# A change to a kernel

A Trainium2 kernel in raw Bass. Each change is traced through the code before it is run; then its result is given, and at the end why.

## The inputs

The reference program's inputs, by name, type and shape:

~~~text
L0_attn_x: float32 [4, 512, 128]
L0_attn_W_in: float32 [128, 512]
L0_attn_conv_w: float32 [256, 1, 4]
L0_attn_conv_b: float32 [256]
L0_attn_W_x: float32 [256, 40]
L0_attn_W_dt: float32 [8, 256]
L0_attn_b_dt: float32 [256]
L0_attn_A_log: float32 [256, 16]
L0_attn_D: float32 [256]
L0_attn_W_out: float32 [256, 128]
L0_ffn_gate_w: float32 [128, 32]
L0_ffn_gate_bias: float32 [32]
L0_ffn_shared_gate_w: float32 [128, 256]
L0_ffn_shared_down_w: float32 [128, 128]
L0_ffn_expert_gate_w: float32 [32, 128, 128]
L0_ffn_expert_down_w: float32 [32, 64, 128]
L1_attn_wq: float32 [128, 128]
L1_attn_wk: float32 [128, 128]
L1_attn_wv: float32 [128, 128]
L1_attn_wo: float32 [128, 128]
L1_attn_Aq: float32 [128, 8]
L1_attn_Bq: float32 [8, 128]
L1_attn_Av: float32 [128, 8]
L1_attn_Bv: float32 [8, 128]
L1_ffn_w_gate: int32 [384, 128]
L1_ffn_w_up: int32 [384, 128]
L1_ffn_w_down: int32 [128, 384]
~~~

## The kernel

This version passes the check below. Parts that the changes do not touch are left out, as marked.

~~~python
from contextlib import ExitStack
import numpy as np
import concourse.bass as bass
from concourse import mybir
F32 = mybir.dt.float32
BF16 = mybir.dt.bfloat16
I32 = mybir.dt.int32
U32 = mybir.dt.uint32
ALU = mybir.AluOpType
ACT = mybir.ActivationFunctionType
AX_X = mybir.AxisListType.X
P = 128
BATCH, SEQ = 4, 512
TILES = BATCH * SEQ // P
TPB = SEQ // P
HALVES = 2
STATES = 16
TAPS = 4
PAD = TAPS - 1
DT_RANK = 8
BC = 2 * STATES
PARTS = 3
EXPERTS, TOPK, EH = 32, 4, 64
PAIRS = EXPERTS // 2
SHARED = PAIRS
EPS = 1e-5
# ... lines 27 to 32 stand in the diff
HIDDEN, HID_CHUNKS = 384, 3
LORA_R, LORA_SCALE = 8, 32.0 / 8.0
QUANT = 1.0 / 127.0
N_STORES = 6
QUADS = 4
PERIODS = 16
W_SLOTS, REP_SLOTS = 4, 3
SCALE = float(DH) ** -0.5
def prepare(nc, D, T, ctx):
    sb = lambda n, s, d=F32: ctx.enter_context(nc.sbuf_tensor(n, s, d))
    sem = lambda n: ctx.enter_context(nc.semaphore(n))
    bank = ctx.enter_context(nc.psum_tensor("bank0", [P, 8, 512], F32))
    XI, RES, BCB, Z = 0, 2, 5, 6
    TURN, LOGITS = 4, 5
    logits = bank[:, LOGITS, :]
    COMB = 4
    stats = sb("stats", [P, TILES, 6])
    mean_var = sb("mean_var", [P, TILES, 2])
    std = sb("std", [P, TILES])
# ... lines 52 to 69 left out
    conv_b = sb("conv_b", [P, HALVES])
    LOW = BC
    W_x = sb("W_x", [P, HALVES, LOW + DT_RANK])
    W_dt = sb("W_dt", [LOW + DT_RANK, HALVES * P])
    b_dt = sb("b_dt", [P, HALVES])
    skip = sb("skip", [P, HALVES])
# ... lines 76 to 83 left out
    xtm, xnP, A = T["xtm"], T["xnP"], T["A"]
    u, sres, low = T["u"], T["sres"], T["low"]
    x_in = [sem(f"x_in{g}") for g in range(BATCH)]
    ident_in, small_in, win_in, proj_in = sem("ident_in"), sem("small_in"), sem("win_in"), sem("proj_in")
    eps_set, pads_set, a_ready, a_neg, tap_ready = (sem(n) for n in ("eps_set", "pads_set", "a_ready", "a_neg", "tap_ready"))
    stat_done, aggr_done, std_done, rstd_done, xn_ready, turned, xnT_ready = (sem(n) for n in (
        "stat_done", "aggr_done", "std_done", "rstd_done", "xn_ready", "turned", "xnT_ready"))
    logits_ready, scores_ready, top_done, route, comb_done, comb_turned, comb_ready = (sem(n) for n in (
        "logits_ready", "scores_ready", "top_done", "route", "comb_done", "comb_turned", "comb_ready"))
    xi_ready, res_ready, u_ready, sres_ready, low_kept, low_ready, z_ready = (sem(n) for n in (
        "xi_ready", "res_ready", "u_ready", "sres_ready", "low_kept", "low_ready", "z_ready"))
    conv_step, conv_ready, conv0_ready, u0_ready = (sem(n) for n in ("conv_step", "conv_ready", "conv0_ready",
                                                                     "u0_ready"))
    abs_done, expz_done, softlog_ready, zpos_done, delta_ready, skip_ready = (
        sem(n) for n in ("abs_done", "expz_done", "softlog_ready", "zpos_done", "delta_ready", "skip_ready"))
    du_ready = sem("du_ready")
# ... lines 100 to 108 left out
    def _(sp):
# ... lines 110 to 112 left out
        sp.dma_start(T["ident"][:], D["ident"]).then_inc(ident_in, 16)
        load_x(1)
        sp.dma_start(W_in[:], D["W_in"]).then_inc(win_in, 16)
        sp.dma_start(taps[:], D["taps"]).then_inc(win_in, 16)
        load_x(2)
        load_x(3)
        for dst, name in proj:
            sp.dma_start(dst, D[name]).then_inc(proj_in, 16)
        for dst, src in T["expert_loads"]:
            sp.dma_start(dst, src).then_inc(T["experts_in"], 16)
# ... lines 123 to 130 left out
        for dst, src in T["w1_loads"]:
            sp.dma_start(dst, src).then_inc(T["w1_in"], 16)
# ... lines 133 to 159 left out
    def _(pool):
        nc.gpsimd.memset(eps[:], EPS).then_inc(eps_set, 1)
        nc.gpsimd.memset(xnP[:, :, 0:PAD], 0.0).then_inc(pads_set, 1)
        for dst, name in small:
            pool.dma_start(dst[:], D[name]).then_inc(small_in, 16)
        pool.wait_ge(proj_in, 16 * n_proj)
        pool.wait_ge(ident_in, 16)
        for k in range(HALVES):
            nc.gpsimd.tensor_tensor(T["skip_diag"][:, k, :], T["ident"][:], skip[:, k:k + 1].to_broadcast([P, P]),
                                    ALU.mult).then_inc(skip_ready, 1)
        pool.wait_ge(skip_ready, HALVES)
    @block.scalar
    def _(act):
# ... lines 173 to 178 left out
        def keep_xnT(b):
            act.wait_ge(turned, b + 1)
            nc.scalar.copy(xnP[:, b, PAD:], bank[:, TURN + b, :]).then_inc(xnT_ready, 1)
        def gates(b):
# ... lines 183 to 185 left out
            nc.scalar.activation(sres[:, b], bank[:, RES:RES + 2, :], ACT.Silu).then_inc(sres_ready, 1)
# ... lines 187 to 237 left out
    def _(dve):
# ... lines 239 to 245 left out
        def normalise(b):
# ... lines 247 to 250 left out
            for n in range(b * TPB, (b + 1) * TPB):
                last = nc.vector.tensor_scalar(xn[:, n, :], xtm[:, n, :], mean_var[:, n, 0:1], rstd[:, n:n + 1],
                                               ALU.subtract, ALU.mult)
            last.then_inc(xn_ready, 1)
# ... lines 255 to 264 left out
        def convolve(b):
# ... lines 266 to 269 left out
            nc.vector.tensor_scalar(conv[:], xi, tap_columns[:, TAPS - 1:TAPS], None, ALU.mult).then_inc(conv_step, 1)
# ... lines 271 to 312 left out
        nc.vector.tensor_tensor(scores[:], scores[:], hit[:, 0], ALU.mult).then_inc(route, 1)
# ... lines 314 to 319 left out
        nc.vector.tensor_tensor(comb[:].rearrange("p n b e -> p b n e"), by_batch(scores[:]),
                                by_batch(winv[:].unsqueeze(2).to_broadcast([P, TILES, EXPERTS])),
                                ALU.mult).then_inc(comb_done, 1)
        for b in range(3, BATCH):
            convolve(b)
        def finish(b):
# ... lines 326 to 329 left out
            nc.vector.tensor_tensor(du[b], delta[b], u[:, b], ALU.mult).then_inc(du_ready, 1)
# ... lines 331 to 336 left out
        nc.vector.tensor_scalar(A[:], A[:], -1.0, None, ALU.mult).then_inc(a_neg, 1)
# ... lines 338 to 342 left out
    def _(pe):
        def turn(b):
            pe.wait_ge(xn_ready, b + 1)
            for n in range(TPB):
                last = nc.tensor.transpose(bank[:, TURN + b, n * P:(n + 1) * P], xn[:, b * TPB + n, :], T["ident"][:])
            last.then_inc(turned, 1)
        def in_proj(b, first):
# ... lines 350 to 355 left out
            for tap in range(TAPS):
                mm = nc.tensor.matmul(bank[:, XI, :], W_tap[:, tap, :], xnP[:, b, tap:tap + SEQ],
                                      start=(tap == 0), stop=(tap == TAPS - 1))
            mm.then_inc(conv0_ready, 1)
            if not first:
                pe.wait_ge(sres_ready, b)
            for k in range(HALVES):
                mm = nc.tensor.matmul(bank[:, RES + k, :], W_in[:, (2 + k) * P:(3 + k) * P], xnP[:, b, PAD:],
                                      start=True, stop=True)
            mm.then_inc(res_ready, 1)
        def b_and_c(b, first):
# ... lines 367 to 369 left out
            for k in range(HALVES):
                mm = nc.tensor.matmul(bank[0:LOW + DT_RANK, BCB, :], W_x[:, k, :], u[:, b, k, :],
                                      start=(k == 0), stop=(k == 1))
            mm.then_inc(low_ready, 1)
        def z(b):
# ... lines 375 to 377 left out
            for k in range(HALVES):
                mm = nc.tensor.matmul(bank[:, Z + k, :], W_dt[LOW:, k * P:(k + 1) * P], low[LOW:, b, :],
                                      start=True, stop=True)
            mm.then_inc(z_ready, 1)
# ... lines 382 to 392 left out
        for n in range(TILES):
            cols = slice(PAD + (n % TPB) * P, PAD + (n % TPB + 1) * P)
            last = nc.tensor.matmul(logits[:, n * EXPERTS:(n + 1) * EXPERTS], xnP[:, n // TPB, cols], gate_w[:],
                                    start=True, stop=True)
        last.then_inc(logits_ready, 1)
# ... lines 398 to 406 left out
        for n in range(TPB):
            last = nc.tensor.transpose(bank[:, COMB, n * P:(n + 1) * P], comb[:, n, :, :].rearrange("p b e -> p (b e)"), T["ident"][:])
        last.then_inc(comb_turned, 1)
# ... lines 410 to 412 left out
def load_c(sp, T, b, q):
    src = T["c_dram"][b, 4 * q:4 * q + 4, :].unsqueeze(0).to_broadcast([32, 4, SEQ])
    sp.dma_start(T["c_rep"][:, q, :], src).then_inc(T["c_in"][q], 16)
def load_weights(sp, T, n):
    e = n // PERIODS * EXPERTS + n % PERIODS * 2
    src = T["comb_dram"][e:e + 2, :].unsqueeze(0).to_broadcast([EH, 2, SEQ])
    sp.dma_start(T["w_rep"][:, n % W_SLOTS, :], src).then_inc(T["w_in"][n % W_SLOTS], 16)
def rep_of(n):
    return n // 8 * 2 + n % 2
def load_rows(sp, T, r, name):
    b, half, gp, slot = r // 4, r // 2 % 2, r % 2, r % REP_SLOTS
    for g in range(2):
        rows = T[name + "_dram"][b, half, 64 * gp + 32 * g:64 * gp + 32 * g + 32, :]
        sp.dma_start(T[name + "_rep"][:, slot, g, :], rows.unsqueeze(1).to_broadcast([32, 4, SEQ])
                     ).then_inc(T[name + "_in"][slot], 16)
def mix(nc, T, ctx):
    sb = lambda n, s, d=F32: ctx.enter_context(nc.sbuf_tensor(n, s, d))
    sem = lambda n: ctx.enter_context(nc.semaphore(n))
    bank = ctx.enter_context(nc.psum_tensor("bank1", [P, 8, 512], F32))
    DBU, SUM, B_BANK, V_BANK, O_BANK, G_BANK = 0, 2, 3, 4, 5, 6
    xnP, A, u, sres, low = T["xnP"], T["A"], T["u"], T["sres"], T["low"]
    delta_rep, du_rep, c_rep, w_rep = T["delta_rep"], T["du_rep"], T["c_rep"], T["w_rep"]
    N, M = PERIODS, PERIODS + 1
    NN, NX = BATCH * PERIODS, BATCH * HALVES
    A_SLOTS, C_SLOTS, G_SLOTS = 6, 4, 5
    dA = sb("dA", [P, A_SLOTS, 2, SEQ])
    h = sb("h", [P, 2, 2, SEQ])
    hC = sb("hC", [P, C_SLOTS, 2, SEQ])
# ... lines 441 to 443 left out
    weighted = sb("weighted", [P, 2, SEQ])
    B_ready, g_ready, v_ready, down_done, sums_done = (sem(n) for n in (
        "B_ready", "g_ready", "v_ready", "down_done", "sums_done"))
# ... lines 447 to 452 stand in the diff
    def last_period(r):
        return r // 2 * 8 + 6 + r % 2
    @block.sync
    def _(sp):
# ... lines 457 to 460 left out
        def next_du(r):
            if REP_SLOTS <= r < 4 * BATCH:
                sp.wait_ge(dBu_done, last_period(r - REP_SLOTS) + 1)
# ... lines 464 to 466 left out
        for n in range(1, NN):
# ... lines 468 to 477 left out
            if n + W_SLOTS - 1 < NN:
# ... lines 479 to 481 left out
            if n >= 11 and past % 2 == 0 and past < 2 * QUADS and b + 1 < BATCH:
                sp.wait_ge(hC_done, b * N + 10 + past)
                load_c(sp, T, b + 1, past // 2)
    @block.tensor
    def _(pe):
# ... lines 487 to 489 left out
        def spread_b(n):
            if n >= NN:
                return
            if n > 0:
                pe.wait_ge(dBu_done, n)
            nc.tensor.matmul(bank[:, B_BANK, :], T["sel_b"][:, n % 8 // 2, :], low[0:STATES, n // N, :], start=True,
                             stop=True).then_inc(B_ready, 1)
        def gate(x):
# ... lines 498 to 500 left out
            if x >= 2:
                pe.wait_ge(silu_ready, x - 1)
# ... lines 503 to 512 left out
        def down(x):
# ... lines 514 to 516 left out
            if i < SHARED:
                pe.wait_ge(weighted_done, b * N + i + 1)
                src = weighted[:, i % 2, :]
            else:
                pe.wait_ge(hidden_done, x + 1)
                src = hidden_shared[:]
            w = T["down"][:, i, :] if i < SHARED else T["shared_down"][:]
            nc.tensor.matmul(bank[:, O_BANK, :], w, src, start=(i == 0), stop=(i == SHARED)).then_inc(down_done, 1)
        def sums(m):
            if m < 0:
                return
            x, q = m // QUADS, m % QUADS
            if q == 0:
                if x > 0:
# ... lines 531 to 537 stand in the diff
            mm.then_inc(sums_done, 1)
        spread_b(0)
        gate(0)
        value(0)
        for x in range(1, 4):
            gate(x)
        for n in range(NN):
# ... lines 545 to 559 left out
            if i >= 2:
                down(x - 2)
            elif b > 0:
                down(x - 3)
# ... lines 564 to 573 stand in the diff
            if n >= NN:
                return
            r = rep_of(n)
            act.wait_ge(T["delta_in"][r % REP_SLOTS], 32 * (r // REP_SLOTS + 1))
            if n >= A_SLOTS:
                act.wait_ge(scan_done, n - A_SLOTS + 1)
# ... lines 580 to 584 left out
        def silu(x):
# ... lines 586 to 590 left out
            nc.scalar.activation(silu_g[:, x % G_SLOTS, :], bank[:, G_BANK + x % 2, :], ACT.Silu).then_inc(silu_ready, 1)
        def keep_y(x):
            act.wait_ge(sums_done, QUADS * (x + 1))
            nc.scalar.copy(u[:, x // 2, x % 2, :], bank[:, SUM, :]).then_inc(y_kept, 1)
        def keep_out(b):
            act.wait_ge(down_done, M * (b + 1))
            nc.scalar.copy(xnP[:, b, PAD:], bank[:, O_BANK, :]).then_inc(out_kept, 1)
# ... lines 598 to 601 left out
        for n in range(NN):
# ... lines 603 to 614 left out
                silu(x + 4)
                if i == N - 1:
                    silu(x + 5)
            if n % 8 == 1 and n > 1:
# ... lines 619 to 625 stand in the diff
    def _(dve):
        def expert_hidden(x):
            b, i = x // M, x % M
            dve.wait_ge(v_ready, x + 1)
            dve.wait_ge(silu_ready, x + 1)
# ... lines 631 to 638 left out
            nc.vector.tensor_tensor(dst, silu_g[:, x % G_SLOTS, :], bank[:, V_BANK, :], ALU.mult).then_inc(hidden_done, 1)
# ... lines 640 to 642 left out
        for n in range(NN):
# ... lines 644 to 646 left out
            if n > 0:
                dve.wait_ge(scan_done, n)
            spread = bank[:, B_BANK, :].unsqueeze(1).to_broadcast([P, 2, SEQ])
            nc.vector.tensor_tensor(bank[:, DBU:DBU + 2, :], du_rep[:, r % REP_SLOTS], spread, ALU.mult
                                    ).then_inc(dBu_done, 1)
            if i == N - 1:
                expert_hidden(x)
            dve.wait_ge(dBu_done, n + 1)
            dve.wait_ge(dA_ready, n + 1)
            if n >= 2:
                dve.wait_ge(hC_done, n - 1)
# ... lines 658 to 663 stand in the diff
            pool.wait_ge(y_kept, x + 1)
            y = u[:, x // 2, x % 2, :]
# ... lines 666 to 677 stand in the diff
                pool.wait_ge(down_done, unit(n - 2) + 1)
            nc.gpsimd.tensor_tensor(weighted[:, i % 2, :], hidden[:, i % 2, :], w_rep[:, n % W_SLOTS, :],
# ... lines 680 to 687 stand in the diff
        src = T[name][b].rearrange("h r c t -> h (r c) t")
        src = src[GH * g:GH * (g + 1)].rearrange("h r t -> r h t")
        sp.dma_start(rows[QK0:QK1, g, :, :], src).then_inc(T["stack_in"][g], 16)
def layer1(nc, D, T, out, ctx):
# ... lines 692 to 699 stand in the diff
    C, NX = HID_CHUNKS, BATCH * HID_CHUNKS
    NQ = TPB
    PCOLS = sum(SEQ - j * P for j in range(NQ))
    first = [sum(SEQ - i * P for i in range(j)) for j in range(NQ + 1)]
    G, NT = GROUPS, BATCH * GROUPS
    v_all = sb("v_all", [P, TILES, P])
    v_aug = sb("v_aug", [P, 2, TPB, GH, 32])
    q_rows, k_rows, q_free = T["q_rows"], T["k_rows"], T["q_free"]
    qk_parts = sb("qk_parts", [P, 2, 2, PARTS, SEQ], BF16)
    mixed = sb("mixed", [P, 2, SEQ])
    w_int = sb("w_int", [P, 3, HIDDEN], I32)
    w_ffn = sb("w_ffn", [P, 3, HIDDEN])
# ... lines 712 to 726 left out
    rowmax = sb("rowmax", [P, NQ, GH])
    negmax = sb("negmax", [P, NQ, GH])
    negrest = sb("negrest", [P, NQ, GH])
    neg_parts = sb("neg_parts", [P, 2, NQ, PARTS, GH], BF16)
    neg_t = sb("neg_t", [PARTS * GH, 2, SEQ], BF16)
    probs = sb("probs", [P, 2, GH, PCOLS])
    avT = sb("avT", [P, SEQ])
    inv_sum = sb("inv_sum", [P, NQ, GH])
    att = sb("att", [P, NQ, P])
    attT = sb("attT", [P, SEQ])
    result = sb("result", [P, NQ, P])
# ... lines 738 to 745 stand in the diff
        "hg_ready", "hv_ready", "silu1_ready", "hid_done", "down_ready", "x2_done"))
    rot_ready, rope_done, v_ready, v_kept, turn_step = (sem(n) for n in (
        "rot_ready", "rope_done", "v1_ready", "v_kept", "turn_step"))
    parts_ready = [sem(f"parts_ready{k}") for k in range(2)]
    parts_out = [sem(f"parts_out{b}") for b in range(BATCH)]
    stack_in = T["stack_in"]
    m_in = [sem(f"m_in{k}") for k in range(2)]
    s1_ready, max_done, neg_step, neg_ready, m_turned, neg_t_ready = (sem(n) for n in (
        "s1_ready", "max_done", "neg_step", "neg_ready", "m_turned", "neg_t_ready"))
    v_set, s2a_ready, s2b_ready, p_a, p_b, av_done, avT_ready, av_turned, inv_done, att_done = (sem(n) for n in (
        "v_set", "s2a_ready", "s2b_ready", "p_a", "p_b", "av_done", "avT_ready", "av_turned", "inv_done", "att_done"))
    att_turned, attT_ready, o_ready, result_ready, result_out = (sem(n) for n in (
        "att_turned", "attT_ready", "o_ready", "result_ready", "result_out"))
    chunks = ([(0, (0, 1, 2, 3)), (1, (0, 1)), (1, (2, 3))] + [(i, (hl,)) for i in (2, 3) for hl in range(GH)])
    NCH = len(chunks)
    EARLY = 2 * NCH
    out_dram = out.rearrange("b (n p) c -> b p n c", p=P)
    block = ctx.enter_context(nc.Block())
    def s1_bank(n):
        return S1 + (n % 2 if n < EARLY else (n - EARLY) % S1_BANKS)
    def s1_before(n):
        for k in range(n - 1, -1, -1):
            if s1_bank(k) == s1_bank(n):
# ... lines 769 to 780 stand in the diff
    def _(sp):
        sp.dma_start(cos[:], D["cos"]).then_inc(table_in, 16)
        sp.dma_start(sin[:], D["sin"]).then_inc(table_in, 16)
        sp.dma_start(w_int[:], D["w_ffn"]).then_inc(wint_in, 16)
        sp.dma_start(w_o[:], D["wo"]).then_inc(wo_in, 16)
        def store_parts(b):
# ... lines 787 to 791 left out
            for c, part, n in ((0, 0, 3), (3, 1, 2), (5, 2, 1)):
                dst = T["k_stack"][b, :, :, c:c + n, :].rearrange("h r c t -> (h r) c t")
                src = qk_parts[:, b % 2, 1, part:part + 1, :].to_broadcast([P, n, SEQ])
                sp.dma_start(dst, src).then_inc(parts_out[b], 16)
        def place_max(t):
            sp.wait_ge(neg_t_ready, t + 1)
            for rows in (q_rows, q_free):
                sp.dma_start(rows[QK1:QK2, t % G, :, :], neg_t[:, t % 2, :]).then_inc(m_in[t % 2], 16)
        def store(b):
            sp.wait_ge(result_ready, b + 1)
# ... lines 802 to 809 stand in the diff
            load_stack(sp, T, t)
        store_parts(1)
        store_parts(2)
        place_max(0)
        store_parts(3)
        for s in range(NT + 2):
            t = s + 3
            if G <= t < NT:
                if t % G == 0:
                    sp.wait_ge(parts_out[t // G], 16 * N_STORES)
                sp.wait_ge(s2b_ready, s * GH)
# ... lines 821 to 827 left out
    def _(pool):
# ... lines 829 to 833 left out
        def split(b, k):
            x, rest = rot_c[:, k, :], rot_s[:, k, :]
            hi, mid, low = (qk_parts[:, b % 2, k, m, :] for m in range(PARTS))
# ... lines 837 to 842 left out
            nc.gpsimd.tensor_copy(hi, x).then_inc(turn_step, 1)
            pool.wait_ge(turn_step, step + 2)
            nc.gpsimd.tensor_tensor(rest, x, hi, ALU.subtract).then_inc(turn_step, 1)
# ... lines 846 to 849 left out
        def gather(t):
            if t >= 2:
                pool.wait_ge(av_done, t - 1)
            b, g = t // G, t % G
            pool.wait_ge(v_kept, b + 1)
            for hl in range(GH):
                c = (GH * g + hl) * DH
# ... lines 857 to 861 left out
        for t in range(NT):
            gather(t)
        pool.wait_ge(v_set, NT)
    @block.tensor
# ... lines 866 to 874 stand in the diff
                pe.wait_ge(x1_ready, b)
            for n in range(TPB):
                mm = nc.tensor.transpose(bank[:, MIXED, n * P:(n + 1) * P], mixed[:, b % 2, n * P:(n + 1) * P],
                                         ident[:])
            mm.then_inc(mixed_turned, 1)
        def turn_xn(b):
# ... lines 881 to 885 left out
            for n in range(TPB):
                mm = nc.tensor.transpose(bank[:, XN[b % 2], n * P:(n + 1) * P], u[:, b, 0, n * P:(n + 1) * P], ident[:])
            mm.then_inc(turned, 1)
        def rotated(b, k):
            if b >= BATCH:
                return
# ... lines 892 to 898 stand in the diff
                mm = nc.tensor.matmul(bank[:, ROT_BANK + j, :], w[:], xnT[:, b, :], start=True, stop=True)
            mm.then_inc(rot_ready, 1)
        def gate(x):
            if x >= NX:
# ... lines 903 to 907 left out
            else:
                pe.wait_ge(silu_ready, x)
            nc.tensor.matmul(bank[:, HG_BANK, :], w_ffn[:, 0, m * P:(m + 1) * P], xnT[:, b, :],
# ... lines 911 to 919 stand in the diff
        def value(b):
            if b == 0:
                pe.wait_ge(mixed_ready, BATCH)
            else:
                pe.wait_ge(x2_done, b)
            for n in range(TPB):
                mm = nc.tensor.matmul(bank[:, VAL_BANK, n * P:(n + 1) * P], xnT[:, b, n * P:(n + 1) * P], w_v[:],
                                      start=True, stop=True)
            mm.then_inc(v_ready, 1)
        def down(b):
            pe.wait_ge(hid_done, (b + 1) * C)
            pe.wait_ge(v_kept, b + 1)
            for n in range(TPB):
                for m in range(C):
                    mm = nc.tensor.matmul(bank[:, X_BANK, n * P:(n + 1) * P], hid[:, m, n * P:(n + 1) * P],
                                          w_ffn[:, 2, m * P:(m + 1) * P], start=(m == 0), stop=(m == C - 1))
            mm.then_inc(down_ready, 1)
        def max_chunk(t, n):
            if t >= NT:
                return
            if n == 0:
                pe.wait_ge(stack_in[t % G], 48 * (t // G + 1))
            i, heads = chunks[n]
            done = t * NCH + n
            if done == 0:
                pe.wait_ge(x1_ready, BATCH)
                pe.wait_ge(xnT_ready, BATCH)
                pe.wait_ge(rows_in, 64)
            if done == EARLY:
                pe.wait_ge(silu_ready, NX)
# ... lines 950 to 954 left out
            for s, hl in enumerate(heads):
                for rows, lo, hi in ((q_free, 0, i * P), (q_rows, i * P, width)):
                    if lo < hi:
                        mm = nc.tensor.matmul(dst[:, s * width + lo:s * width + hi],
                                              rows[0:QK1, t % G, hl, i * P:(i + 1) * P],
                                              k_rows[0:QK1, t % G, hl, lo:hi], start=True, stop=True)
            mm.then_inc(s1_ready, 1)
        def early(b, k):
            for n in early_chunks(b, k):
                max_chunk(n // NCH, n % NCH)
        def turn_max(t):
# ... lines 966 to 974 left out
            if t > G and t % G == 2:
                pe.wait_ge(attT_ready, t // G)
            for i in range(NQ):
                src = neg_parts[:, t % 2, i].rearrange("p j h -> p (j h)")
                mm = nc.tensor.matmul(bank[0:PARTS * GH, M_BANK, i * P:(i + 1) * P], src, identb[:],
                                      start=True, stop=True)
            mm.then_inc(m_turned, 1)
        def scores(t, hl, half):
            if t >= NT:
                return
            h = t * GH + hl
            if hl == 0 and half == 0:
                pe.wait_ge(m_in[t % 2], 32 * (t // 2 + 1))
            if h > 0:
                pe.wait_ge((p_a, p_b)[half], h)
# ... lines 990 to 996 stand in the diff
                    if lo < hi:
                        mm = nc.tensor.matmul(bank[:, S2 + min(j, 2), at + lo - j * P:at + hi - j * P],
                                              k_rows[0:QK2, t % G, hl, j * P:(j + 1) * P],
                                              rows[0:QK2, t % G, hl, lo:hi], start=True, stop=True)
            mm.then_inc((s2a_ready, s2b_ready)[half], 1)
        def values(t, tiles):
            if not 0 <= t < NT:
                return
            if tiles[0] == 0:
                pe.wait_ge(v_set, t + 1)
# ... lines 1007 to 1013 stand in the diff
                    mm = nc.tensor.matmul(bank[32 * hl:32 * hl + 32, AV_BANK, j * P:SEQ], v_aug[:, t % 2, j, hl, :],
                                          probs[:, t % 2, hl, first[j]:first[j + 1]],
                                          start=(j == 0), stop=(j == NQ - 1))
            if tiles[-1] == NQ - 1:
                mm.then_inc(av_done, 1)
        def turn_values(t):
# ... lines 1020 to 1025 left out
            if t >= G and t % G == 0:
                pe.wait_ge(result_ready, t // G)
            for n in range(NQ):
                mm = nc.tensor.transpose(bank[:, T_BANK, n * P:(n + 1) * P], avT[:, n * P:(n + 1) * P], ident[:])
            mm.then_inc(av_turned, 1)
        def turn_att(b):
            pe.wait_ge(att_done, b * G + G)
            pe.wait_ge(neg_t_ready, min((b + 1) * G + 2, NT))
            for n in range(NQ):
                mm = nc.tensor.transpose(bank[:, M_BANK, n * P:(n + 1) * P], att[:, n, :], ident[:])
            mm.then_inc(att_turned, 1)
        def project(b):
            pe.wait_ge(attT_ready, b + 1)
            pe.wait_ge(neg_t_ready, min((b + 1) * G + 3, NT))
            for n in range(NQ):
                mm = nc.tensor.matmul(bank[:, T_BANK, n * P:(n + 1) * P], attT[:, n * P:(n + 1) * P], w_o[:],
                                      start=True, stop=True)
            mm.then_inc(o_ready, 1)
        pe.wait_ge(T["w1_in"], 16 * T["n_w1"])
        for k in range(2):
# ... lines 1046 to 1057 stand in the diff
        up(0)
        turn_xn(1)
        turn_mixed(2)
        gate(1)
# ... lines 1062 to 1067 left out
        turn_mixed(3)
        down(0)
        gate(3)
        up(3)
        rotated(1, 0)
        value(1)
# ... lines 1074 to 1086 stand in the diff
            rotated(b, 0)
            up(C * b)
            early(b, 0)
            gate(C * b + 1)
            early(b, 1)
# ... lines 1092 to 1094 left out
            early(b, 2)
            rotated(b, 1)
            up(C * b + 1)
            early(b, 3)
            gate(C * b + 2)
            early(b, 4)
            up(C * b + 2)
            early(b, 5)
            early(b, 6)
            down(b)
            early(b, 7)
# ... lines 1106 to 1138 left out
    def _(act):
# ... lines 1140 to 1145 left out
        def keep_xnT(b):
            act.wait_ge(turned, b + 1)
            nc.scalar.copy(xnT[:, b, :], bank[:, XN[b % 2], :]).then_inc(xnT_ready, 1)
        def silu(x):
# ... lines 1150 to 1152 left out
            if x >= C:
                act.wait_ge(hid_done, x - C + 1)
            nc.scalar.activation(silu_g[:, x % C, :], bank[:, HG_BANK, :], ACT.Silu).then_inc(silu_ready, 1)
# ... lines 1156 to 1159 left out
        def keep_max(t):
# ... lines 1161 to 1165 left out
            nc.scalar.copy(neg_t[:, t % 2, :], bank[0:PARTS * GH, M_BANK, :]).then_inc(neg_t_ready, 1)
        def exps(t, hl, half):
# ... lines 1168 to 1172 left out
            if half == 0:
                act.wait_ge(s2a_ready, h + 1)
                src = bank[:, S2:S2 + 2, :].rearrange("p a c -> p (a c)")[:, 0:first[2]]
                nc.scalar.activation(probs[:, t % 2, hl, 0:first[2]], src, ACT.Exp, scale=SCALE).then_inc(p_a, 1)
# ... lines 1177 to 1225 left out
            exps(s, 2, 1)
            keep_values(s - 1)
            exps(s, 3, 0)
            exps(s, 3, 1)
# ... lines 1230 to 1239 stand in the diff
            xs = xtm[:, b * TPB:(b + 1) * TPB, :]
            nc.vector.tensor_tensor(xs, xs, bank[:, MIXED, :].rearrange("p (n c) -> p n c", c=P),
                                    ALU.add).then_inc(x1_ready, 1)
            dve.wait_ge(x1_ready, b + 1)
# ... lines 1244 to 1248 left out
        def normalise_input(b):
# ... lines 1250 to 1253 left out
            for n in range(b * TPB, (b + 1) * TPB):
                xn = u[:, b, 0, (n - b * TPB) * P:(n - b * TPB + 1) * P]
                ins = nc.vector.tensor_scalar(xn, xtm[:, n, :], mean_var[:, n, 0:1], rstd[:, n:n + 1], ALU.subtract,
                                              ALU.mult)
            ins.then_inc(xn_ready, 1)
        def lora_weights():
            dve.wait_ge(lora_ready, 1)
            for w, k in ((w_q, 0), (w_v, 1)):
                nc.vector.scalar_tensor_tensor(out=w[:], in0=bank[:, LORA, k * P:(k + 1) * P], scalar=LORA_SCALE,
                                               in1=w[:], op0=ALU.mult, op1=ALU.add).then_inc(w_ready, 1)
            dve.wait_ge(w_ready, 2)
            for w, ws in ((w_q, w_qs), (w_k, w_ks)):
                nc.vector.tensor_copy(ws[:, 0::2], w[:, 1::2]).then_inc(w_ready, 1)
                nc.vector.tensor_copy(ws[:, 1::2], w[:, 0::2]).then_inc(w_ready, 1)
        def rope(b, k):
# ... lines 1269 to 1276 left out
            nc.vector.tensor_tensor(rot_c[:, k, :], bank[:, ROT_BANK, :], cos[:], ALU.mult).then_inc(rope_done, 1)
            nc.vector.tensor_tensor(rot_s[:, k, :], bank[:, ROT_BANK + 1, :], sin[:], ALU.mult).then_inc(rope_done, 1)
        def hidden(x):
            b, m = x // C, x % C
            dve.wait_ge(silu_ready, x + 1)
# ... lines 1282 to 1284 left out
            nc.vector.tensor_tensor(hid[:, m, :], silu_g[:, m, :], bank[:, HV_BANK, :], ALU.mult).then_inc(hid_done, 1)
        def add_ffn(b):
            dve.wait_ge(down_ready, b + 1)
            xs = xtm[:, b * TPB:(b + 1) * TPB, :]
            nc.vector.tensor_tensor(xs, xs, bank[:, X_BANK, :].rearrange("p (n c) -> p n c", c=P),
                                    ALU.add).then_inc(x2_done, 1)
        def reduce_chunk(t, n):
# ... lines 1292 to 1297 left out
            src = bank[:, s1_bank(done), 0:len(heads) * width].rearrange("p (h k) -> p h k", k=width)
            nc.vector.reduce_max(rowmax[:, i, heads[0]:heads[-1] + 1], src, AX_X).then_inc(max_done, 1)
        def split_max(t):
            if t >= NT:
                return
            dve.wait_ge(max_done, (t + 1) * NCH)
            nc.vector.tensor_scalar(negmax[:], rowmax[:], -1.0, None, ALU.mult).then_inc(neg_step, 1)
# ... lines 1305 to 1307 left out
            hi, mid, low = (neg_parts[:, t % 2, :, j, :] for j in range(PARTS))
            nc.vector.tensor_copy(hi, negmax[:]).then_inc(neg_step, 1)
            dve.wait_ge(neg_step, 4 * t + 2)
            nc.vector.tensor_tensor(negrest[:], negmax[:], hi, ALU.subtract).then_inc(neg_step, 1)
# ... lines 1312 to 1315 left out
        def early(b, k):
            for n in early_chunks(b, k):
                reduce_chunk(n // NCH, n % NCH)
                if n % NCH == NCH - 1:
                    split_max(n // NCH)
        def normalise(t):
            if not 0 <= t < NT:
                return
            g = t % G
            dve.wait_ge(av_turned, t + 1)
            src = bank[:, T_BANK, :].rearrange("p (n h d) -> p n h d", n=NQ, h=GH)
            nc.vector.reciprocal(inv_sum[:], src[:, :, :, DH]).then_inc(inv_done, 1)
            dve.wait_ge(inv_done, t + 1)
            if g == 0 and t > 0:
                dve.wait_ge(att_turned, t // G)
            dst = att[:, :, g * GH * DH:(g + 1) * GH * DH].rearrange("p n (h d) -> p n h d", h=GH)
            nc.vector.tensor_tensor(dst, src[:, :, :, 0:DH], inv_sum[:].unsqueeze(3).to_broadcast([P, NQ, GH, DH]),
                                    ALU.mult).then_inc(att_done, 1)
        def finish(b):
            dve.wait_ge(o_ready, b + 1)
            if b > 0:
                dve.wait_ge(result_out, 16 * b)
# ... lines 1338 to 1346 stand in the diff
        statistics(1)
        mix_outputs(3)
        normalise_input(1)
        rope(0, 0)
# ... lines 1351 to 1355 left out
        hidden(2)
        statistics(3)
        add_ffn(0)
        normalise_input(3)
# ... lines 1360 to 1371 stand in the diff
            hidden(C * b)
            early(b, 0)
            early(b, 1)
            early(b, 2)
            rope(b, 1)
            hidden(C * b + 1)
            early(b, 3)
            early(b, 4)
            hidden(C * b + 2)
            early(b, 5)
            early(b, 6)
            add_ffn(b)
            early(b, 7)
        for s in range(NT + 2):
# ... lines 1386 to 1393 left out
            for n in range(8, NCH):
                reduce_chunk(s + 2, n)
            split_max(s + 2)
        dve.wait_ge(result_ready, BATCH)
def program(nc, D, out):
    with ExitStack() as ctx:
        T = {}
        def tensors(stack, table):
            for name, (shape, dt) in table.items():
                T[name] = stack.enter_context(nc.sbuf_tensor(name, shape, dt))
        tensors(ctx, {
            "xtm": ([P, TILES, P], F32), "ident": ([P, P], F32), "identb": ([P, P], BF16),
            "u": ([P, BATCH, HALVES, SEQ], F32), "xnP": ([P, BATCH, PAD + SEQ], F32),
            "w_out": ([P, HALVES, P], F32), "w_q": ([P, P], F32), "w_k": ([P, P], F32), "w_v": ([P, P], F32),
            "lora_a": ([LORA_R, 2, P], F32), "lora_b": ([LORA_R, 2, P], F32)})
        T["w1_loads"] = [(T["lora_a"][:, 0, :], D["Aq_t"]), (T["lora_a"][:, 1, :], D["Av_t"]),
                         (T["lora_b"][:, 0, :], D["Bq"]), (T["lora_b"][:, 1, :], D["Bv"]),
                         (T["w_q"][:], D["wq"]), (T["w_k"][:], D["wk"]), (T["w_v"][:], D["wv"])]
        T["n_w1"] = len(T["w1_loads"])
        T["w1_in"] = ctx.enter_context(nc.semaphore("w1_in"))
        T["experts_in"] = ctx.enter_context(nc.semaphore("experts_in"))
        with ExitStack() as layer0:
            loaded = {
                "sel_b": ([STATES, QUADS, P], F32), "sel_sum": ([P, 32], F32),
# ... lines 1418 to 1420 left out
            tensors(layer0, {
                "A": ([P, HALVES, QUADS, QUADS], F32), "sres": ([P, BATCH, HALVES, SEQ], F32),
                "last_delta": ([P, HALVES, SEQ], F32), "last_du": ([P, HALVES, SEQ], F32),
                "low": ([BC + DT_RANK, BATCH, SEQ], F32), "skip_diag": ([P, HALVES, P], F32),
                "delta_rep": ([P, REP_SLOTS, 2, SEQ], F32), "du_rep": ([P, REP_SLOTS, 2, SEQ], F32),
                "c_rep": ([P, QUADS, SEQ], F32), "w_rep": ([P, W_SLOTS, SEQ], F32)})
            for name, shape in (("c_dram", (BATCH, STATES, SEQ)), ("comb_dram", (BATCH * EXPERTS, SEQ)),
                                ("delta_dram", (BATCH, HALVES, P, SEQ)), ("du_dram", (BATCH, HALVES, P, SEQ))):
                T[name] = nc.dram_tensor(name, shape, F32, kind="Internal").ap()
            for name, n in (("c_out", 2), ("delta_out", BATCH), ("du_out", BATCH), ("c_in", QUADS), ("w_in", W_SLOTS),
                            ("delta_in", REP_SLOTS), ("du_in", REP_SLOTS)):
                T[name] = [layer0.enter_context(nc.semaphore(f"{name}{k}")) for k in range(n)]
            T["comb_out"] = layer0.enter_context(nc.semaphore("comb_out"))
# ... lines 1434 to 1438 left out
        with ExitStack() as last:
# ... lines 1440 to 1442 left out
            T["stack_in"] = [last.enter_context(nc.semaphore(f"stack_in{g}")) for g in range(GROUPS)]
            with ExitStack() as stage:
                layer1(nc, D, T, out, stage)
def kernel(**inputs):
    import ml_dtypes
    import numpy as np
# ... lines 1449 to 1451 left out
    I = {k: np.asarray(v) for k, v in inputs.items()}
    bf16 = ml_dtypes.bfloat16
    def halves(a):
        return a.reshape((HALVES, P) + a.shape[1:]).swapaxes(0, 1)
    ident = np.eye(P, dtype=np.float32)
    sel_b = np.zeros((STATES, QUADS, 32, QUADS), np.float32)
    for r in range(STATES):
        sel_b[r, r // QUADS, :, r % QUADS] = 1
    sel_sum = np.repeat(np.eye(32, dtype=np.float32), QUADS, axis=0)
    packed = lambda a: a.reshape(HALVES, 4, 32, QUADS, 4).transpose(2, 4, 0, 3, 1).reshape(P, HALVES, QUADS, 4)
# ... lines 1462 to 1464 left out
    theta = (np.arange(SEQ, dtype=np.float32)[:, None]
             / np.float32(10000.0) ** (np.arange(0, DH, 2, dtype=np.float32) / DH)[None, :])
    spread = lambda t: np.tile(np.repeat(t.T, 2, axis=0), (HEADS, 1))
    sign = np.tile(np.array([-1, 1], np.float32), P // 2)[:, None]
    row, at = np.arange(QK0)[:, None], (np.arange(SEQ) % P)[None, :]
    k_mask = np.where(at == 2 * row, 2.0 ** -48, np.where(at == 2 * row + 1, 2.0 ** 48, 0.0))
    q_mask = np.where(at < 2 * row, -2.0 ** 78, np.where(at == 2 * row, -2.0 ** -18, 0.0))
    ffn = np.stack([I["L1_ffn_w_gate"].T, I["L1_ffn_w_up"].T,
# ... lines 1473 to 1480 stand in the diff
        "taps": np.broadcast_to(I["L0_attn_conv_w"][0:P, 0, :].T[None], (P, TAPS, P)),
        "conv_b": halves(I["L0_attn_conv_b"]), "tap_columns": I["L0_attn_conv_w"][P:, 0, :],
        "W_x": np.concatenate([w_x[:, :, DT_RANK:], w_x[:, :, 0:DT_RANK]], axis=2), "W_dt": I["L0_attn_W_dt"],
        "b_dt": halves(I["L0_attn_b_dt"]), "a_log": packed(I["L0_attn_A_log"]), "D": halves(I["L0_attn_D"]),
        "W_out": halves(I["L0_attn_W_out"]), "gate_w": I["L0_ffn_gate_w"],
        "gate_bias": np.broadcast_to(I["L0_ffn_gate_bias"][None, :], (P, EXPERTS)),
# ... lines 1487 to 1489 left out
        "ident": ident, "identb": ident.astype(bf16), "sel_b": sel_b.reshape(STATES, QUADS, P), "sel_sum": sel_sum,
        "iota": np.broadcast_to(np.arange(EXPERTS, dtype=np.float32)[None, :], (P, EXPERTS)),
    }
    nc = bacc.Bacc("TRN2", target_bir_lowering=False, num_devices=1)
    feed, D = {}, {}
    for name, a in arrays.items():
        a = np.ascontiguousarray(a)
        feed["in_" + name] = a
        D[name] = nc.dram_tensor("in_" + name, a.shape, mb.dt.from_np(a.dtype), kind="ExternalInput").ap()
    out = nc.dram_tensor("out_0", (BATCH, SEQ, P), mb.dt.float32, kind="ExternalOutput").ap()
    program(nc, D, out)
    r = run_bass_kernel_spmd(nc, [feed], core_ids=[0])
    return r.results[0]["out_0"]
~~~

## The check

Each version is built for the chip and then run in the instruction-level simulator with its race detector on. The run must end, and the outputs must be finite and agree with the reference within bounds. A version can fail by a data race, a semaphore race, a deadlock, NaN or inf, wrong values, a read of memory that it has not written, or a refusal by the build. The simulator fills memory that was never written with NaN and refuses most reads of bytes that still belong to an earlier tile.

## Change 1, to the kernel above

~~~diff
--- before.py
+++ after.py
@@ -27,6 +27,7 @@
 HEADS, DH = 16, 8
 GROUPS, GH = 4, 4
 COMBOS = 6
+MAMBA = (3, 6, 4, 5)
 QK0 = 64
 QK1 = QK0 + COMBOS * DH
 QK2 = QK1 + PARTS
@@ -447,6 +448,7 @@
     dA_ready, silu_ready, out_kept, y_kept = (sem(n) for n in ("dA_ready", "silu_ready", "out_kept", "y_kept"))
     zero_set, dBu_done, scan_done, hidden_done = (sem(n) for n in ("zero_set", "dBu_done", "scan_done", "hidden_done"))
     hC_done, weighted_done, y_done = (sem(n) for n in ("hC_done", "weighted_done", "y_done"))
+    hC_last, y_last, mamba_done = (sem(n) for n in ("hC_last", "y_last", "mamba_done"))
     block = ctx.enter_context(nc.Block())
     def unit(n):
         return n // N * M + n % N
@@ -531,7 +533,7 @@
                     pe.wait_ge(y_kept, x)
                 nc.tensor.matmul(bank[:, SUM, :], T["skip_diag"][:, x % 2, :], u[:, x // 2, x % 2, :], start=True,
                                  stop=False)
-            pe.wait_ge(hC_done, 2 * m + 2)
+            pe.wait_ge(hC_done, min(2 * m + 2, NN - 1))
             for g in range(4):
                 mm = nc.tensor.matmul(bank[32 * g:32 * g + 32, SUM, :], T["sel_sum"][:],
                                       hC[:, (2 * m + g // 2) % C_SLOTS, g % 2, :], start=False, stop=(q == QUADS - 1))
@@ -564,10 +566,21 @@
                 if i == 1:
                     down(x - 2)
             value(x + 2 if i == N - 1 else x + 1)
+        def mamba(b):
+            pe.wait_ge(y_done, HALVES * (b + 1))
+            for k in range(HALVES):
+                nc.tensor.matmul(bank[:, MAMBA[b], :], T["w_out"][:, k, :], u[:, b, k, :], start=(k == 0), stop=(k == 1)
+                                 ).then_inc(mamba_done, 1)
         last = BATCH * M - 1
+        pe.wait_ge(dBu_done, NN)
+        mamba(0)
+        pe.wait_ge(hC_last, 1)
         sums(NN // 2 - 1)
         for x in range(last - 2, last + 1):
             down(x)
+        pe.wait_ge(silu_ready, last)
+        mamba(1)
+        pe.wait_ge(mamba_done, 2 * HALVES)
     @block.scalar
     def _(act):
         def decay(n):
@@ -619,7 +632,6 @@
                 keep_y(n // 8 - 1)
             if i == 1 and n > 1:
                 keep_out(n // N - 1)
-        keep_y(NX - 1)
         keep_out(BATCH - 1)
         act.wait_ge(out_kept, BATCH)
     @block.vector
@@ -658,6 +670,16 @@
             nc.vector.tensor_tensor_scan(row(h[:, n % 2]), row(dA[:, n % A_SLOTS]), row(bank[:, DBU:DBU + 2, :]), 0.0,
                                          ALU.mult, ALU.add).then_inc(scan_done, 1)
             expert_hidden(x + 1 if i == N - 1 else x)
+        last = NN - 1
+        dve.wait_ge(scan_done, NN)
+        dve.wait_ge(T["c_in"][QUADS - 1], 16 * BATCH)
+        dve.wait_ge(sums_done, (last - C_SLOTS) // 2 + 1)
+        nc.vector.tensor_tensor(hC[:, last % C_SLOTS], h[:, last % 2],
+                                c_rep[:, QUADS - 1, :].unsqueeze(1).to_broadcast([P, 2, SEQ]), ALU.mult).then_inc(hC_last, 1)
+        dve.wait_ge(sums_done, QUADS * NX)
+        nc.vector.tensor_tensor(u[:, BATCH - 1, 1, :], bank[:, SUM, :], sres[:, BATCH - 1, 1, :], ALU.mult
+                                ).then_inc(y_last, 1)
+        dve.wait_ge(y_last, 1)
     @block.gpsimd
     def _(pool):
         def gated(x):
@@ -666,12 +688,13 @@
             nc.gpsimd.tensor_tensor(y, y, sres[:, x // 2, x % 2, :], ALU.mult).then_inc(y_done, 1)
         for n in range(NN):
             b, i, q, x = n // N, n % N, n % 8 // 2, unit(n)
-            pool.wait_ge(scan_done, n + 1)
-            pool.wait_ge(T["c_in"][q], 16 * (b + 1))
-            if n >= C_SLOTS:
-                pool.wait_ge(sums_done, (n - C_SLOTS) // 2 + 1)
-            nc.gpsimd.tensor_tensor(hC[:, n % C_SLOTS], h[:, n % 2],
-                                    c_rep[:, q, :].unsqueeze(1).to_broadcast([P, 2, SEQ]), ALU.mult).then_inc(hC_done, 1)
+            if n < NN - 1:
+                pool.wait_ge(scan_done, n + 1)
+                pool.wait_ge(T["c_in"][q], 16 * (b + 1))
+                if n >= C_SLOTS:
+                    pool.wait_ge(sums_done, (n - C_SLOTS) // 2 + 1)
+                nc.gpsimd.tensor_tensor(hC[:, n % C_SLOTS], h[:, n % 2],
+                                        c_rep[:, q, :].unsqueeze(1).to_broadcast([P, 2, SEQ]), ALU.mult).then_inc(hC_done, 1)
             pool.wait_ge(hidden_done, x + 1)
             pool.wait_ge(T["w_in"][n % W_SLOTS], 16 * (n // W_SLOTS + 1))
             if n >= 2:
@@ -680,8 +703,7 @@
                                     ALU.mult).then_inc(weighted_done, 1)
             if n % 8 == 2 and n > 2:
                 gated(n // 8 - 1)
-        gated(NX - 1)
-        pool.wait_ge(y_done, NX)
+        pool.wait_ge(y_done, NX - 1)
 def load_stack(sp, T, t):
     b, g = t // GROUPS, t % GROUPS
     for rows, name in ((T["q_rows"], "q_stack"), (T["k_rows"], "k_stack"), (T["q_free"], "q_stack")):
@@ -692,8 +714,8 @@
     sb = lambda n, s, d=F32: ctx.enter_context(nc.sbuf_tensor(n, s, d))
     sem = lambda n: ctx.enter_context(nc.semaphore(n))
     bank = ctx.enter_context(nc.psum_tensor("bank2", [P, 8, 512], F32))
-    MAMBA, MIXED, XN, LORA = 3, 0, (1, 7), 7
-    HG_BANK, ROT_BANK, HV_BANK, X_BANK, VAL_BANK = 2, 3, 5, 6, 6
+    MIXED, XN, LORA = 0, (1, 7), 7
+    HG_BANK, ROT_BANK, HV_BANK, X_BANK, VAL_BANK = 2, 3, 6, 5, 5
     S1, S1_BANKS, S2, AV_BANK, M_BANK, T_BANK = 0, 3, 3, 6, 7, 7
     xtm, ident, identb, xnP, u = T["xtm"], T["ident"], T["identb"], T["xnP"], T["u"]
     w_q, w_k, w_v, lora_a, lora_b = T["w_q"], T["w_k"], T["w_v"], T["lora_a"], T["lora_b"]
@@ -738,8 +760,8 @@
     table_in, wint_in, rows_in, wo_in, eps_set, ones_set = (sem(n) for n in (
         "table_in", "wint_in", "rows_in", "wo_in", "eps1_set", "ones_set"))
     lora_ready, w_ready, w_cast = (sem(n) for n in ("lora_ready", "w_ready", "w_cast"))
-    mamba_ready, mixed_ready, mixed_turned, x1_ready = (sem(n) for n in (
-        "mamba_ready", "mixed_ready", "mixed_turned", "x1_ready"))
+    mamba_later, mixed_ready, mixed_turned, x1_ready = (sem(n) for n in (
+        "mamba_later", "mixed_ready", "mixed_turned", "x1_ready"))
     stat_done, aggr_done, std_done, rstd_done, xn_ready, turned, xnT_ready = (sem(n) for n in (
         "stat1_done", "aggr1_done", "std1_done", "rstd1_done", "xn1_ready", "turned1", "xnT1_ready"))
     hg_ready, hv_ready, silu_ready, hid_done, down_ready, x2_done = (sem(n) for n in (
@@ -769,12 +791,8 @@
                 return k
         return None
     def early_chunks(b, k):
-        if b == 1:
-            return [k - 4] if k >= 4 else []
-        if b == 0:
-            return []
-        n = 4 + 9 * (b - 2) + k
-        return [n] if k < 7 else [n, n + 1]
+        n = NCH * (b - 2) + (0, 2, 3, 4, 6, 7, 8, 9)[k]
+        return range(n, n + (2, 1, 1, 2, 1, 1, 1, 2)[k])
     def batch_of(t):
         return t // G if 0 <= t < NT and t % G == G - 1 else None
     @block.sync
@@ -802,8 +820,7 @@
             sp.dma_start(out_dram[b], result[:]).then_inc(result_out, 16)
         for rows, name, lo, hi in ((q_rows, "q_mask", 0, QK0), (k_rows, "k_mask", 0, QK0), (q_free, "no_mask", 0, QK0),
                                    (k_rows, "ones", QK1, QK2)):
-            src = D[name].unsqueeze(1).to_broadcast([hi - lo, G * GH, SEQ])
-            sp.dma_start(rows[lo:hi].rearrange("p g h t -> p (g h) t"), src).then_inc(rows_in, 16)
+            sp.dma_start(rows[lo:hi].rearrange("p g h t -> p (g h t)"), D[name]).then_inc(rows_in, 16)
         store_parts(0)
         sp.wait_ge(parts_out[0], 16 * N_STORES)
         for t in range(G):
@@ -866,9 +883,9 @@
     def _(pe):
         def mamba(b):
             for k in range(HALVES):
-                mm = nc.tensor.matmul(bank[:, MAMBA + b, :], T["w_out"][:, k, :], u[:, b, k, :],
+                mm = nc.tensor.matmul(bank[:, MAMBA[b], :], T["w_out"][:, k, :], u[:, b, k, :],
                                       start=(k == 0), stop=(k == 1))
-            mm.then_inc(mamba_ready, 1)
+            mm.then_inc(mamba_later, 1)
         def turn_mixed(b):
             pe.wait_ge(mixed_ready, b + 1)
             if b >= 1:
@@ -892,7 +909,7 @@
             pe.wait_ge(xnT_ready, b + 1)
             if b + k == 0:
                 pe.wait_ge(w_ready, 6)
-                pe.wait_ge(mixed_ready, 2)
+                pe.wait_ge(mixed_ready, 3)
             else:
                 pe.wait_ge(rope_done, 2 * (2 * b + k))
             for j, w in enumerate(((w_q, w_qs), (w_k, w_ks))[k]):
@@ -911,9 +928,7 @@
                              start=True, stop=True).then_inc(hg_ready, 1)
         def up(x):
             b, m = x // C, x % C
-            if x == 0:
-                pe.wait_ge(mixed_ready, 3)
-            else:
+            if x > 0:
                 pe.wait_ge(hid_done, x)
             nc.tensor.matmul(bank[:, HV_BANK, :], w_ffn[:, 1, m * P:(m + 1) * P], xnT[:, b, :],
                              start=True, stop=True).then_inc(hv_ready, 1)
@@ -990,7 +1005,7 @@
             elif half == 0:
                 pe.wait_ge(rope_done, 4 * BATCH)
             else:
-                pe.wait_ge(hid_done, NX)
+                pe.wait_ge(x2_done, BATCH)
             for j in (2 * half, 2 * half + 1):
                 at = 2 * P if j == 3 else 0
                 for rows, lo, hi in ((q_rows, j * P, (j + 1) * P), (q_free, (j + 1) * P, SEQ)):
@@ -1007,7 +1022,7 @@
                 if t > 0:
                     pe.wait_ge(avT_ready, t)
                 else:
-                    pe.wait_ge(x2_done, BATCH)
+                    pe.wait_ge(hid_done, NX)
                 pe.wait_ge(p_b, (t + 1) * GH)
             for j in tiles:
                 for hl in range(GH):
@@ -1046,12 +1061,10 @@
             mm = nc.tensor.matmul(bank[:, LORA, k * P:(k + 1) * P], lora_a[:, k, :], lora_b[:, k, :],
                                   start=True, stop=True)
         mm.then_inc(lora_ready, 1)
-        mamba(0)
-        mamba(1)
         turn_mixed(0)
         mamba(2)
+        turn_mixed(1)
         mamba(3)
-        turn_mixed(1)
         turn_xn(0)
         rotated(0, 0)
         gate(0)
@@ -1074,13 +1087,9 @@
         gate(4)
         turn_xn(3)
         up(4)
-        early(1, 4)
         rotated(1, 1)
-        early(1, 5)
         gate(5)
-        early(1, 6)
         up(5)
-        early(1, 7)
         down(1)
         gate(6)
         for b in range(2, BATCH):
@@ -1230,10 +1239,10 @@
     @block.vector
     def _(dve):
         def mix_outputs(b):
-            dve.wait_ge(mamba_ready, b + 1)
             if b >= 2:
+                dve.wait_ge(mamba_later, b - 1)
                 dve.wait_ge(mixed_turned, b - 1)
-            nc.vector.tensor_tensor(mixed[:, b % 2, :], xnP[:, b, PAD:], bank[:, MAMBA + b, :],
+            nc.vector.tensor_tensor(mixed[:, b % 2, :], xnP[:, b, PAD:], bank[:, MAMBA[b], :],
                                     ALU.add).then_inc(mixed_ready, 1)
         def statistics(b):
             dve.wait_ge(mixed_turned, b + 1)
@@ -1338,9 +1347,9 @@
             nc.vector.tensor_tensor(result[:], xtm[:, b * TPB:(b + 1) * TPB, :],
                                     bank[:, T_BANK, :].rearrange("p (n c) -> p n c", c=P),
                                     ALU.add).then_inc(result_ready, 1)
-        lora_weights()
         mix_outputs(0)
         mix_outputs(1)
+        lora_weights()
         statistics(0)
         mix_outputs(2)
         normalise_input(0)
@@ -1360,12 +1369,8 @@
         hidden(3)
         rope(1, 0)
         hidden(4)
-        early(1, 4)
         rope(1, 1)
-        early(1, 5)
-        early(1, 6)
         hidden(5)
-        early(1, 7)
         add_ffn(1)
         for b in range(2, BATCH):
             rope(b, 0)
@@ -1473,8 +1478,8 @@
                     I["L1_ffn_w_down"].T.reshape(HID_CHUNKS, P, P).swapaxes(0, 1).reshape(P, HIDDEN)], axis=1)
     arrays = {
         "cos": spread(np.cos(theta)), "sin": spread(np.sin(theta)) * sign,
-        "q_mask": q_mask.astype(bf16), "k_mask": k_mask.astype(bf16), "no_mask": np.zeros((QK0, SEQ), bf16),
-        "ones": np.ones((PARTS, SEQ), bf16), "w_ffn": ffn,
+        "q_mask": np.tile(q_mask, (1, HEADS)).astype(bf16), "k_mask": np.tile(k_mask, (1, HEADS)).astype(bf16),
+        "no_mask": np.zeros((QK0, HEADS * SEQ), bf16), "ones": np.ones((PARTS, HEADS * SEQ), bf16), "w_ffn": ffn,
         "Aq_t": I["L1_attn_Aq"].T, "Av_t": I["L1_attn_Av"].T, "Bq": I["L1_attn_Bq"], "Bv": I["L1_attn_Bv"],
         "wq": I["L1_attn_wq"], "wk": I["L1_attn_wk"], "wv": I["L1_attn_wv"], "wo": I["L1_attn_wo"],
         "x": I["L0_attn_x"], "W_in": I["L0_attn_W_in"],
~~~

### Trace

1. The hunks in order.
- Global `MAMBA = (3, 6, 4, 5)`.
- `mix` gains semaphores hC_last, y_last and mamba_done. `sums` waits for `min(2 * m + 2, NN - 1)`.
- PE in `mix` gains mamba(0) in bank 3 and mamba(1) in bank 6.
- ACT loses `keep_y(NX - 1)`. DVE gains the last hC product and the last gated y. Pool skips hC at n=63 and loses `gated(NX - 1)`.
- `layer1` moves HV to bank 6 and X/VAL to bank 5. mamba_ready becomes mamba_later, and `early_chunks` is rewritten.
- The mask DMAs take full-width sources. The waits in rotated, up, scores and values change.
- PE and DVE order changes: batch 1 early chunks are gone and lora_weights comes later. The host arrays are tiled.

2. hC count. Pool now increments hC_done for n=0..62, so 63 in all. sums(0) waits for 2, sums(30) for 62, sums(31) for 63. The scan of n=63 waits for `n - 1` = 62. SP waits at most for 2*16+10+6 = 48. No printed wait needs 64. sums(31) also follows `pe.wait_ge(hC_last, 1)`.

3. Last hC on DVE. It writes slot 63%4 = 3, last read by sums(29) (periods 58, 59). It waits for sums_done (63-4)//2+1 = 30, exactly sums 0..29. The earlier Pool write of slot 3 (n=59) is ordered through hC_done, PE and sums_done. h[:, 1] comes from scan 63, covered by `dve.wait_ge(scan_done, NN)`, a real semaphore as the Trainium skill's Vector page asks for same-engine read-after-write. c_rep quad 3 of batch 3 needs 16*4 = 64 on c_in[3], and the wait is 16*BATCH. Closed.

4. Last y. Formerly ACT copied SUM to u and Pool multiplied by sres. Now DVE multiplies bank 2 by sres[:, 3, 1] straight into u[:, 3, 1, :]. One PSUM input and one SBUF input are legal on VectorE. sums_done reaches 32 after sums(31), and the wait is QUADS*NX = 32. The old u[:, 3, 1] is read by the skip matmul in sums(28), earlier in PE order and so covered. `dve.wait_ge(y_last, 1)` completes it before the block ends.

5. y_kept and y_done. keep_y runs at n=9,17,...,57 for x=0..6, so y_kept reaches 7; sums(28) waits for 7. gated runs at n=10,...,58 for x=0..6, so y_done reaches 7, and Pool waits for NX-1 = 7. mamba(0) needs 2 and mamba(1) needs 4. Both are reachable without the tail.

6. Can the tail wait in a circle? PE waits for dBu_done 64. DVE's dBu(63) needs spread_b(62) and earlier scans, none of which needs sums(31). The hC_last wait needs sums 0..29 and expert_hidden(67). Its hidden_shared slot was last read by down(50). Value(67)'s call stands in part in unprinted loop lines, but those precede the added tail and are unchanged. Pool at n=63 waits for hidden_done 67 and down_done unit(61)+1 = 65, and down(64) is issued in trip 63. down(65..67) follow sums(31), which needs nothing of Pool's n=63. Then keep_out(3) gets down_done 68. No circle.

7. Bank 3 in `mix`. It is B_BANK, read only by the dBu product; `pe.wait_ge(dBu_done, NN)` closes it. The SUM group is open in bank 2 and O in bank 5 at that time; the Trainium skill's PSUM page confines a start's clearing to its own bank, so mamba's start does no harm there.

8. Bank 6 in `mix`. Last unit is 67. G_BANK + x%2 puts unit 66 in bank 6 and 67 in bank 7. `pe.wait_ge(silu_ready, last)` is 67, so silu 0..66 have finished. silu(67) may run, but in bank 7. Closed. Each mamba matmul increments, 2*2 = 4 = `2 * HALVES`.

9. Do the sums survive into `layer1`? bank1 and bank2 are both [P, 8, 512] fp32, 16 KiB per partition, which is all of PSUM, so they share a base and bank k is the same bytes. The bytes are written by completed matmuls, and PE waits for mamba_done before its block ends. u and xnP already cross the same block end without any semaphore. First writes in `layer1`: LORA bank 7, MIXED bank 0, mamba(2) bank 4, mamba(3) bank 5. None is 3 or 6. The remaining question, whether a new name resets written state, has no support in the code: the allocations are contexts of the build and emit no instruction shown.

10. w_out for the earlier use. Its load stands in unprinted lines. The former first use had only a w1_in wait, and w1_loads lacks w_out, so its arrival was awaited in an earlier block; whether before `mix`'s PE tail is not printed. If it is among the expert loads, the expert matmuls need that same semaphore. No fault can be shown.

11. Bank 3/4 reuse. rotated(0, 0) writes 3 and 4 and waits for mixed_ready 3, so mix_outputs 0, 1, 2 (banks 3, 6, 4) have read. up(0) writes bank 6 with no wait of its own, but PE has already passed that wait in rotated(0, 0), and the reader of bank 6 is mix_outputs(1). value(0) writes bank 5 after mixed_ready 4. Later up(x) waits for hid_done x; down(b) for v_kept b+1; value(b) for x2_done b.

12. Start order. PE: LORA, turn_mixed(0), mamba(2), turn_mixed(1), mamba(3), turn_xn(0). DVE: mix 0, mix 1, lora_weights, statistics(0), mix 2, normalise_input(0), statistics(1), mix 3. turn_mixed(1) needs mixed_ready 2 and x1_ready 1; statistics(0) needs mixed_turned 1 and lora_ready, both issued before. mix 2 waits for mamba_later 1 and mix 3 for 2, as mamba(2), mamba(3) give. normalise_input(2) and (3) overwrite u only after those waits; for batches 0 and 1 the mamba reads ended in `mix`.

13. Attention reuse. scores half 1 writes bank 5 and waits for x2_done 4: add_ffn's read of X is over, and v_kept was met by down. Half 0 writes 3 and 4 after rope_done 16. values write bank 6 after hid_done 12, the readers of HV. Matches the swap.

14. Chunks. NCH = 1+2+8 = 11, EARLY = 22. The starts 0,2,3,4,6,7,8,9 with counts 2,1,1,2,1,1,1,2 cover 0..10; batch 3 covers 11..21. Pacing on two banks in batch 2: PE's chunks 4,5 need 2,3 reduced, done by DVE early 1 and 2 before rope(2,1), whose matmul PE has issued. Chunk 6 needs 4, after hidden(7), already fed. Chunk 8 needs 6, before hidden(8). Chunks 9,10 need 7,8; DVE reduces 7 after hidden(8) and 8 after that, ahead of add_ffn. No deadlock.

15. Is turn_max(0) now too early? Chunk 10 moves from k=6 to k=7 of batch 2. The hidden lines 1092 to 1094 lie between k=1 and k=2; a turn_max(0) there in batch 2 would already have hung the old order, so it can only be in batch 3 or later. split_max(0) ends batch 2 on DVE. place_max(0) then proceeds.

16. Masks. [64, 512] tiled 16 times gives [64, 8192]; the destination is 64 × (4*4*512) = 64 × 8192. ones is 3 × 8192 for QK1:QK2. Same order g, h, t; four DMAs give rows_in 64. Each row is 16 KiB contiguous, with few descriptors.

17. Weighing. No fault was found. The riskiest access is DVE's read of banks 3 and 6 in `layer1` of sums written under bank1's name; `pe.wait_ge(mamba_done, 2 * HALVES)` plus the absence of any intermediate write closes it. The residue is the unprinted w_out wait. The forecast is a pass.

Verdict before the run: it passes the check (chance of passing: 87 in 100).

### Result

The version read memory that it had not written, or went out of bounds.

~~~text
RuntimeError: Attempt to read data for psum tensor bank2 (id: 3) accessed memory that's potentially conflicting with
  - bank1 (line 432, 
~~~

## Trying a fix

Step 9 raised this fault and dismissed it. The message, cut after "line 432", refuses a read through `bank2` (id 3) of bytes that count as `bank1`'s; line 432 is where the changed file allocates `bank1`. In `mix`, the added `mamba(0)` and `mamba(1)` write banks 3 and 6 under the name `bank1`. In `layer1`, `mix_outputs(0)` and `mix_outputs(1)` read those banks through `bank2`, a separate allocation that no matmul of `layer1` has written there. The same bytes and a completed semaphore wait do not carry ownership across the names. The moved `mamba` calls set it off. A repair that leaves these `mamba` calls in `mix` and the reads of their banks in `layer1` needs one tensor that lives through both stages. Since [P, 8, 512] in F32 fills PSUM, it cannot stand beside `bank0`, so all three stages have to share it. Allocating it in `program` does that and mends both reads.

~~~diff
--- before.py
+++ after.py
@@ -43,5 +43,5 @@
     sb = lambda n, s, d=F32: ctx.enter_context(nc.sbuf_tensor(n, s, d))
     sem = lambda n: ctx.enter_context(nc.semaphore(n))
-    bank = ctx.enter_context(nc.psum_tensor("bank0", [P, 8, 512], F32))
+    bank = T["bank"]
     XI, RES, BCB, Z = 0, 2, 5, 6
     TURN, LOGITS = 4, 5
@@ -430,5 +430,5 @@
     sb = lambda n, s, d=F32: ctx.enter_context(nc.sbuf_tensor(n, s, d))
     sem = lambda n: ctx.enter_context(nc.semaphore(n))
-    bank = ctx.enter_context(nc.psum_tensor("bank1", [P, 8, 512], F32))
+    bank = T["bank"]
     DBU, SUM, B_BANK, V_BANK, O_BANK, G_BANK = 0, 2, 3, 4, 5, 6
     xnP, A, u, sres, low = T["xnP"], T["A"], T["u"], T["sres"], T["low"]
@@ -714,5 +714,5 @@
     sb = lambda n, s, d=F32: ctx.enter_context(nc.sbuf_tensor(n, s, d))
     sem = lambda n: ctx.enter_context(nc.semaphore(n))
-    bank = ctx.enter_context(nc.psum_tensor("bank2", [P, 8, 512], F32))
+    bank = T["bank"]
     MIXED, XN, LORA = 0, (1, 7), 7
     HG_BANK, ROT_BANK, HV_BANK, X_BANK, VAL_BANK = 2, 3, 6, 5, 5
@@ -1418,4 +1418,5 @@
         T["w1_in"] = ctx.enter_context(nc.semaphore("w1_in"))
         T["experts_in"] = ctx.enter_context(nc.semaphore("experts_in"))
+        T["bank"] = ctx.enter_context(nc.psum_tensor("bank", [P, 8, 512], F32))
         with ExitStack() as layer0:
             loaded = {
~~~

The sums in banks 3 and 6 are now written and read through one tensor, and `mamba_done` at 4 completes them before the block ends. PSUM still holds one allocation of 16 KiB per partition, so space is unchanged. Stage borders must order accesses to the shared tensor, as they already do for `u` and `xnP`. The remaining risk is a later fault in `layer1` that the refused read hid, in its new order or bank swap. A pass is likely. Chance of passing: 87 in 100.

The patched version passed the check.

The run confirms that one `bank` for all stages removes the refusal and that no later fault was hidden; the patched version was not run on a chip. It mends the lifetime in the code: `bank` now lives until its last reader, with no wait, bank or matmul changed. Each allocation fills PSUM, so the addresses are the same as well: on a chip the patched program would do what the failing one does, and only the refusal by the check is gone. It gives up the refusal of reads of an earlier stage's leftovers. "have to share it" is too strong: a tensor allocated after `bank0` is released could serve `mix` and `layer1` alone.

## Why change 1 failed

The check refuses most reads of bytes that still belong to an earlier tile, so a value should be read through the tensor that it was written through, and that tensor should live from write to read. Before the change, `layer1` ran `mamba(0)` and `mamba(1)` itself into `bank[:, MAMBA + b, :]`, so writer and reader shared one allocation.

The data order was never at fault: `pe.wait_ge(mamba_done, 2 * HALVES)` holds PE until both results are complete. The Trainium skill's PSUM page has data persist within a process, so a chip would likely return the right sums even from the failing version; this was not run on a chip.

The trace in hindsight. Step 9 went wrong. It asked whether "a new name resets written state", then closed the question with "the allocations are contexts of the build and emit no instruction shown". That assumed bytes are tracked by address alone, although the check states that most reads of bytes that still belong to an earlier tile are refused. The two `psum_tensor` lines were printed, and no printed line of `layer1` writes banks 3 and 6 before `mix_outputs(0)`, so the code was enough.

Its comparison with u and xnP bears on order, not on ownership: these are allocated once in `program` and keep one name across the phases. Step 17 repeated the error, naming the riskiest read correctly and closing it with a semaphore wait. The patched version gives `bank` the same standing as u and xnP.

To carry over. When a change leaves a write in an earlier phase than its read, check that both go through the same allocated tensor and that it stays allocated from write to read; equal addresses and a completed semaphore do not satisfy a checker that tracks which tensor owns the bytes.
